# A change to a kernel

A Trainium2 kernel in raw Bass. Each change is traced through the code before it is run; then its result is given, and at the end why.

## The inputs

The reference program's inputs, by name, type and shape:

~~~text
x: float32 [2, 1024, 256]
ctx_1024: float32 [2, 64, 256]
L0_attn_W_in: float32 [256, 64]
L0_attn_b_in: float32 [64]
L0_attn_W_gate: float32 [256, 256]
L0_attn_b_gate: float32 [256]
L0_attn_W_out: float32 [256, 256]
L0_attn_b_out: float32 [256]
L0_attn_A: float32 [64, 64]
L0_attn_Bm: float32 [64, 64]
L0_attn_C: float32 [256, 64]
L0_attn_D: float32 [256, 64]
L0_xattn_Wq: float32 [256, 256]
L0_xattn_bq: float32 [256]
L0_xattn_Wk: float32 [256, 256]
L0_xattn_bk: float32 [256]
L0_xattn_Wv: float32 [256, 256]
L0_xattn_bv: float32 [256]
L0_xattn_Wo: float32 [256, 256]
L0_xattn_bo: float32 [256]
L0_ffn_Wr: float32 [256, 8]
L0_ffn_br: float32 [8]
L0_ffn_W_up: float32 [4, 256, 682]
L0_ffn_b_up: float32 [4, 682]
L0_ffn_W_down: float32 [8, 682, 256]
L0_ffn_b_down: float32 [8, 256]
~~~

## The kernel

This version passes the check below. Parts that the changes do not touch are left out, as marked.

~~~python
from contextlib import ExitStack
import concourse.bass as bass
from concourse import mybir
def decoder_block(
    nc, x, ctx, w_in, b_in, w_gate, b_gate, w_out, b_out, a_mat, b_mat, c_mat, d_mat,
    wq, bq, wk, bk, wv, bv, wo, bo, wr, br, w_up, b_up, w_down, b_down, out,
):
    F32, F32R, BF16 = mybir.dt.float32, mybir.dt.float32r, mybir.dt.bfloat16
    F16 = mybir.dt.float16
    I32, U32 = mybir.dt.int32, mybir.dt.uint32
    ALU, ACT, AX = mybir.AluOpType, mybir.ActivationFunctionType, mybir.AxisListType
    B, T, D = x.shape
    P = 128
    KC = D // P
    TOK = B * T
    L = 8
    CH = T // L
    NT = TOK // P
    NB = 4
    BLK = TOK // NB
    TPB = BLK // P
    NS = w_in.shape[1]
    SE = ctx.shape[1]
    DK = 16
    HD = D // DK
    PR = HD // 2
    E = wr.shape[1]
# ... lines 28 to 35 left out
    RW = D + E
# ... lines 37 to 47 left out
    with es:
# ... lines 49 to 53 left out
        def place(name, shape, dt, at=None):
# ... lines 55 to 67 left out
        ident = place("ident", [P, P], F32)
        ones_f = place("ones_f", [P, P], F32)
        ones_r = place("ones_r", [P, P], F32R)
        ones_b = place("ones_b", [P, P], BF16)
# ... lines 72 to 74 left out
        pidx = place("pidx", [P, 1], I32)
        pbits = place("pbits", [P, 8], I32)
        pf = place("pf", [P, 8], F32)
        col_i = place("col_i", [P, P], I32)
        col_f = place("col_f", [P, P], F32)
        colm_i = place("colm_i", [P, P], I32)
        col7_f = place("col7_f", [P, P], F32)
        half_mask = place("half_mask", [P, 2], F32)
        mask_hi3 = place("mask_hi3", [P, 8], F32)
# ... lines 84 to 120 left out
        X = place("X", [P, NT, RW], F32)
        PHASE3 = top[0]
        b_out_all = place("b_out_all", [P, D], F32)
# ... lines 124 to 144 left out
        W1 = place("W1", [P, D], F32)
# ... lines 146 to 148 left out
        ATT = place("ATT", [P, TPB, D], F32)
        ATH = place("ATH", [P, 2, KC, P], F32R)
        ATL = place("ATL", [P, 2, KC, P], F32R)
        PW = place("PW", [NS, L + 1, NS], F32, offset_of["ATT"])
# ... lines 153 to 165 left out
        win_s = staged("win_s", [P, KC, P])
# ... lines 167 to 170 left out
        ab_s = staged("ab_s", [P, NS])
        mx_s = staged("mx_s", [P, P])
        cd_s = staged("cd_s", [P, KC, P])
        cdt_s = staged("cdt_s", [P, D])
        ctx_s = staged("ctx_s", [P, D])
        ctd_s = staged("ctd_s", [P, KC, B, 2, SE])
# ... lines 177 to 237 left out
        bank = [es.enter_context(nc.psum_tensor(f"bank{k}", [P, 512], F32)) for k in range(8)]
        step_table = bank[7][:, 256:256 + 8 * ROUNDS].rearrange("p (r j) -> p r j", j=8)
        high_part = bank[7][:, 384:385].bitcast(I32)
        ident_e = bank[7][:, 392:392 + E]
        def sem(name):
            return es.enter_context(nc.semaphore(name))
        filled = [sem(f"filled{k}") for k in range(8)]
        moved = [sem(f"moved{k}") for k in range(8)]
# ... lines 246 to 261 left out
        def product(name, k):
            turn_of[name] = (k, uses[k])
            uses[k] += 1
        POWERS = [1 << k for k in range(9)]
        def xt_products(n):
# ... lines 267 to 273 stand in the diff
            product(("u", n), 2 + n % 2)
            product(("pw", POWERS[n]), 4)
# ... lines 276 to 282 stand in the diff
        GATE_UNITS = {-1: (4, 5), 2: (6,), 3: (7,)}
        GATE_BANKS = (2, 3, 2, 4, 2, 3, 4, 5)
        Y_BANKS = ((2, 3), (2, 3), (4, 5), (4, 5))
# ... lines 286 to 381 left out
        def bank_of(name):
            return bank[turn_of[name][0]]
        def wait_filled(eng, name):
            k, u = turn_of[name]
            eng.wait_ge(filled[k], u + 1)
        def wait_moved(eng, name):
            k, u = turn_of[name]
            eng.wait_ge(moved[k], u + 1)
# ... lines 390 to 393 left out
        def phase2_over(eng):
            wait_moved(eng, ("lgt", NB - 1))
        def sem_filled(name):
            return filled[turn_of[name][0]]
        def sem_moved(name):
            return moved[turn_of[name][0]]
        x_in = [sem(f"x_in{n}") for n in range(NB)]
        ab_in, cd_in, win_in, wg_in, wout_in, wq_in, wo_in = [
            sem(n) for n in ("ab_in", "cd_in", "win_in", "wg_in", "wout_in", "wq_in", "wo_in")]
# ... lines 403 to 408 stand in the diff
        xh_made, xb_added = sem("xh_made"), sem("xb_added")
        tw1_made = sem("tw1_made")
        h_start = sem("h_start")
# ... lines 412 to 443 left out
        dve_step, act_step, pool_step = sem("dve_step"), sem("act_step"), sem("pool_step")
        def chain(eng, s):
            count = [0]
            def link(ins):
                count[0] += 1
                ins.then_inc(s, 1)
                eng.wait_ge(s, count[0])
# ... lines 451 to 453 left out
            return ap.rearrange("(b c j) d -> c b j d", b=B, c=CH)
        @block.sync
        def _(sp):
# ... lines 457 to 467 stand in the diff
            with nc.allow_non_contiguous_dma(reason="short bias columns"):
                sp.dma_start(b_gate_c[:], b_gate.rearrange("(c p) -> p c", p=P)).then_inc(bias1_in, 16)
                sp.dma_start(b_out_all[:], b_out.rearrange("(a n) -> a n", a=1).to_broadcast([P, D]))\
                    .then_inc(bias1_in, 16)
                sp.dma_start(bq_c[:], bq.rearrange("(c p) -> p c", p=P)).then_inc(bias1_in, 16)
                sp.dma_start(ctx_s[:], ctx.rearrange("b s d -> (b s) d")).then_inc(kv_in, 16)
                sp.dma_start(wk_s[:], wk.rearrange("(c p) n -> p c n", p=P)).then_inc(kv_in, 16)
                sp.dma_start(wv_s[:], wv.rearrange("(c p) n -> p c n", p=P)).then_inc(kv_in, 16)
                sp.dma_start(bk_c[:], bk.rearrange("(c p) -> p c", p=P)).then_inc(kv_in, 16)
                sp.dma_start(bv_all[:], bv.rearrange("(a n) -> a n", a=1).to_broadcast([P, D])).then_inc(kv_in, 16)
# ... lines 478 to 480 left out
            with nc.allow_non_contiguous_dma(reason="short bias columns"):
                sp.dma_start(bo_all[:], bo.rearrange("(a n) -> a n", a=1).to_broadcast([P, D]))\
                    .then_inc(bias2_in, 16)
                sp.dma_start(br_all[:], br.rearrange("(a n) -> a n", a=1).to_broadcast([P, E]))\
# ... lines 485 to 503 left out
            for n in range(NB):
# ... lines 505 to 509 left out
                else:
                    sp.wait_ge(ks_in, KS_IN)
                    sp.wait_ge(km_made, 4)
                    sp.wait_ge(w_lo, 3)
# ... lines 514 to 520 left out
                sp.dma_start(QS[KQ:P, r, 2:PR, :].bitcast(F32),
                             NMT[0:32, r:r + 1, :].to_broadcast([32, PR - 2, BLK]).bitcast(F32))\
# ... lines 523 to 533 left out
            def load_down(e):
# ... lines 535 to 544 left out
                sp.dma_start(WDR[3 * FR:P, e % 2, FC - 1, :], b_down[e:e + 1, :].to_broadcast([2, D]))\
# ... lines 546 to 550 left out
            for b in range(B):
                sp.dma_start(by_tiles(summed)[:, b], X[:, NT // B * b:NT // B * (b + 1), 0:D]).then_inc(summed_out, 16)
            sp.wait_ge(routed_made, 1)
            for b in range(B):
                sp.dma_start(by_tiles(routed)[:, b], X[:, NT // B * b:NT // B * (b + 1), :]).then_inc(routed_out, 16)
# ... lines 556 to 571 left out
                sp.dma_start(os_[:, 2 * q:2 * q + 2, :], Y[:, 2 * q:2 * q + 2, :]).then_inc(y_out, 16)
            sp.wait_ge(y_out, 8 * NT)
            sp.wait_ge(summed_out, 16 * B)
            sp.wait_ge(routed_out, 16 * B)
# ... lines 576 to 586 stand in the diff
            pool.wait_ge(mx_made, 1)
            link(pool.memset(HU[0:NS, :].rearrange("p (b i c) -> p b i c", b=B, i=L)[:, :, 0, :], 0.0))
            pool.memset(HS[:, :, 0:1], 0.0).then_inc(starts_zero, 1)
            pool.wait_ge(starts_zero, 1)
            link(pool.memset(neg_half[:], -0.5))
            link(pool.iota(pidx[:], pattern=[[0, 1]], base=0, channel_multiplier=1))
            link(pool.iota(col_i[:], pattern=[[1, P]], base=0, channel_multiplier=0))
# ... lines 594 to 598 left out
                    link(pool.memset(first[:, h, j:j + 1], value))
            link(pool.memset(low_count[:], 0.0))
            link(pool.memset(low_count[:, 2:3], (P * NT - 2 * TOP + TOP) / 16.0))
            link(pool.memset(reset_g[:], 1.0))
# ... lines 603 to 609 stand in the diff
            pool.wait_ge(pool_consts, 1)
            pool.memset(VB[:], 0.0).then_inc(vb_init, 1)
            pool.wait_ge(vb_init, 1)
# ... lines 613 to 624 stand in the diff
                                        pattern=[[-4, PR], [-1, 2], [0, SE]], channel_multiplier=1))
            pool.tensor_copy(SEL[:], sel_s[:].rearrange("p j h k -> p j (h k)")).then_inc(sel_made, 1)
            pool.wait_ge(sel_made, 1)
            link(pool.tensor_copy(row_f[:], pidx[:]))
# ... lines 629 to 631 left out
            link(pool.tensor_copy(stack_one[:, 0:1], edge[:, 2:3]))
            link(pool.tensor_tensor(stack_low[:, 0:1], edge[:, 0:1], edge[:, 1:2], ALU.subtract))
            link(pool.tensor_tensor(stack_low[:, 1:2], edge[:, 1:2], edge[:, 2:3], ALU.subtract))
            link(pool.tensor_tensor(stack_low[:, 1:2], stack_low[:, 1:2], edge[:, 3:4], ALU.add))
# ... lines 636 to 641 stand in the diff
                for b in range(B):
                    pool.tensor_tensor(
                        KM[:, b, c], kt_s[:, c, b * SE:(b + 1) * SE].unsqueeze(1).to_broadcast([P, HD // KC, SE]),
                        mask_hi3[:].unsqueeze(2).to_broadcast([P, HD // KC, SE]), ALU.mult).then_inc(km_made, 1)
# ... lines 646 to 650 left out
            def scale(k, width=1, shifted=True):
                at = slice(k, k + width)
                pool.wait_ge(ln_var, k + width)
                link(pool.tensor_scalar(var_eps[:, at].unsqueeze(2), mean_var[:, at, 1:2], EPS, None, ALU.add))
# ... lines 655 to 660 left out
            for g in UNITS:
# ... lines 662 to 664 left out
                if n is not None:
# ... lines 666 to 668 left out
                    xs = X[:, TPB * n:TPB * (n + 1), 0:D]
                    pool.tensor_tensor(xs, xs, bo_all[:].unsqueeze(1).to_broadcast([P, TPB, D]), ALU.add)\
                        .then_inc(bo_added, 1)
                if live(g, "z2"):
# ... lines 673 to 675 left out
                    if t < BY_POOL:
                        pool.tensor_scalar(X[:, t, 0:D], X[:, t, 0:D], mean_var[:, k, 0:1], rstd[:, k:k + 1],
# ... lines 678 to 684 left out
            def down_low(e):
# ... lines 686 to 693 left out
                pool.tensor_tensor(WDL[:, e % 3, FC - 1], last, WDH[:, e % 3, FC - 1].bitcast(F32), ALU.add)\
# ... lines 695 to 707 left out
            for e in range(E):
                if e:
                    pool.wait_ge(scattered[e - 1], 32)
                for h in range(2):
                    wait_moved(pool, ("dn", e, h))
                    pool.indirect_dma_start(
                        summed, bass.IndirectOffsetOnAxis(ap=idx[:, 2 * e + h:2 * e + h + 1].bitcast(U32), axis=0),
                        OUT[:, (2 * e + h) % 4, :], None, compute_op=ALU.add).then_inc(scattered[e], 16)
# ... lines 716 to 718 left out
                scale(2 * NT + 4 * q, 4, shifted=False)
        @block.scalar
        def _(act):
            link = chain(act, act_step)
# ... lines 723 to 728 stand in the diff
                act.activation(w[0][:], src[:], ACT.Copy).then_inc(w_hi, 1)
            whole(WIN, win_s, win_in)
            def x_high(n):
                for c in range(KC):
                    wait_filled(act, ("xt", n, c))
                    act.activation(XH[:, n, c], bank_of(("xt", n, c))[:], ACT.Copy).then_inc(xh_made, 1)
            x_high(0)
            for n in range(NB):
                if n + 1 < NB:
# ... lines 738 to 741 left out
                act.activation(HU[NS:P, n * BLK:(n + 1) * BLK], bank_of(("u", n))[NS:P, :], ACT.Identity,
                               bias=b_in_c[NS:P, :]).then_inc(sem_moved(("u", n)), 1)
                m = POWERS[n]
                wait_filled(act, ("tw", m))
# ... lines 746 to 753 stand in the diff
                wait_filled(act, ("gate", g))
                act.activation(G[:, n, c], bank_of(("gate", g))[:], ACT.Sigmoid,
                               bias=b_gate_c[:, c:c + 1]).then_inc(sem_moved(("gate", g)), 1)
            for i in range(L):
                if POWER_AT.get(i, 256) < 256:
                    m = POWER_AT[i]
                    wait_filled(act, ("tw", m))
# ... lines 761 to 766 stand in the diff
            act.wait_ge(kv_in, 80)
            act.wait_ge(head_masks, 1)
            for k in range(len(LEVELS)):
# ... lines 770 to 772 left out
                if k in KT_AT:
                    c = KT_AT[k]
                    wait_filled(act, ("kt", c))
                    act.activation(kt_s[:, c], bank[c][:, 0:B * SE], ACT.Identity, bias=bk_c[:, c:c + 1])\
                        .then_inc(moved[c], 1)
                if k == 2:
                    wait_moved(act, ("kt", 0))
                    wait_moved(act, ("kt", 1))
                    got = kt_s[:].rearrange("p c (b s) -> p c b s", b=B)
                    for h in range(2):
                        act.activation(kf_s[:, :, :, h, :], got, ACT.Copy, scale=half_mask[:, h:h + 1])\
                            .then_inc(kf_made, 1)
                if k == 3:
                    act.wait_ge(kf_made, 2)
                    act.activation(kh_s[:], kf_s[:], ACT.Copy).then_inc(kh_made, 1)
            gate_out(3)
            def normalise(which, t):
                k = norm_at[which, t]
                act.wait_ge(*((ln_scale, t + 1) if which == 1 else (ln3_shift, t // 4 + 1)))
                r = Y[:, t, :] if which == 3 else X[:, t, 0:D]
# ... lines 793 to 806 left out
            for g in UNITS:
                n = block_of(g, "x1t")
                if n is not None:
                    for c in range(KC):
# ... lines 811 to 814 left out
                        act.activation(X1[n][:, c], bank[c][:], ACT.Copy).then_inc(moved[c], 1)
# ... lines 816 to 819 left out
                for half in range(2):
# ... lines 821 to 823 left out
                    if half == 0 and block_of(g, "nmt") is not None:
# ... lines 825 to 828 left out
                        if n == 0:
                            act.wait_ge(ks_in, KS_IN)
                            act.wait_ge(km_made, 4)
                            act.wait_ge(w_lo, 3)
                        elif n >= 2:
                            wait_filled(act, ("sc", n - 2, 1))
                        act.activation(QS[KQ:P, n % 2, 0, :], bank[0][0:32, :], ACT.Copy).then_inc(qm_made, 1)
                        act.activation(NMT[0:32, n % 2, :], bank[0][0:32, :], ACT.Copy).then_inc(moved[0], 1)
# ... lines 837 to 848 left out
                if live(g, "att"):
# ... lines 850 to 853 left out
                    act.activation(ATH[:, t % 2], bank_of(("att", t))[:, 0:D], ACT.Copy).then_inc(ath_made, 1)
                n = batch_of(g, 0)
                if n is not None:
# ... lines 857 to 859 left out
                    act.activation(LGT[:], bank_of(("lg", n))[:, 0:P], ACT.Copy).then_inc(sem_moved(("lg", n)), 1)
# ... lines 861 to 871 left out
            act.activation(X[:, :, D:RW], S2[:], ACT.Copy).then_inc(routed_made, 1)
# ... lines 873 to 883 left out
            def up_high(g, part=None):
# ... lines 885 to 890 left out
                if part is None:
                    act.activation(WUH[:, g % 2], WUR[:, g % 2], ACT.Copy).then_inc(wu_hi, 1)
# ... lines 893 to 917 left out
            def middle_high(e, p):
# ... lines 919 to 930 left out
                if p < FPAIRS - 1:
                    act.activation(MH[:, e % 4, 2 * p:2 * p + 2], mid, ACT.Copy).then_inc(mh_made, 1)
                else:
                    act.activation(MH[:, e % 4, FC - 2], mid[:, 0], ACT.Copy)
                    act.activation(MH[:, e % 4, FC - 1], mid[:, 1], ACT.Identity, bias=stack_one[:, 0:1],
                                   scale=stack_sign[:, 0:1]).then_inc(mh_made, 1)
            for step in expert_steps:
                e = step[1]
                if step[0] == "gt":
# ... lines 940 to 942 left out
                    act.activation(FTH[:, e % 4], bank_of(step)[:, :].rearrange("p (c n) -> p c n", c=KC), ACT.Copy)\
# ... lines 944 to 954 left out
        def _(pe):
            order = [0] * 8
            def turn(name):
                k, u = turn_of[name]
                assert order[k] == u, name
                order[k] += 1
                if u:
                    pe.wait_ge(moved[k], u)
                return bank[k]
# ... lines 964 to 972 left out
            def keep_busy(b, n):
                for _ in range(n):
                    pe.matmul(bank[b][:, :], ones_b[:], ones_b[:].unsqueeze(1).to_broadcast([P, 4, P]),
                              start=True, stop=True)
            ALLP = slice(None)
            def power(m):
                l = POWERS.index(m)
                o = turn(("pw", m))
# ... lines 981 to 985 left out
                rhs = PW[:, 1:m + 1, :] if m < L else (PW[:, L, :] if m == L else PB[:, l - 4, :])
                own = PW[:, m, :] if m <= L else PB[:, l - 4, :]
                pe.matmul(o[0:NS, 0:width * NS], TW[:, l, :], rhs, start=True, stop=True).then_inc(filled[4], 1)
                if m < 256:
                    o = turn(("tw", m))
                    pe.matmul(o[0:NS, 0:NS], own, TW[:, l, :], start=True, stop=True).then_inc(filled[5], 1)
            def x_transposed(n):
                pe.wait_ge(x_in[n], 16)
                for c in range(KC):
                    o = turn(("xt", n, c))
# ... lines 996 to 1010 stand in the diff
                wait_moved(pe, ("xt", n, 0))
                wait_moved(pe, ("xt", n, 1))
                split_matmuls(o[:, :], [
# ... lines 1014 to 1038 stand in the diff
                o = turn(("gate", g)) if half == 0 else bank_of(("gate", g))
                c = half
                for a, b in ((0, 0), (0, 1), (1, 0)):
                    last = pe.matmul(o[:, :], WG[a][:, c, m * P:(m + 1) * P], (XH, XL)[b][:, n, c],
                                     start=(half == 0 and (a, b) == (0, 0)), stop=(half == 1 and (a, b) == (1, 0)))
                if half == 1:
                    last.then_inc(sem_filled(("gate", g)), 1)
            for i in range(L):
                o = turn(("step", i))
                if i:
# ... lines 1049 to 1054 stand in the diff
                    power(POWER_AT[i])
            for k, d in enumerate(LEVELS):
                o = turn(("carry", k))
                if k:
# ... lines 1059 to 1062 left out
                own = PW[:, L, :] if k == 0 else PB[:, k - 1, :]
                pe.matmul(o[0:NS, 0:B * (CH - d)], own, HS[:, :, 1:1 + CH - d], start=True, stop=True)\
# ... lines 1065 to 1067 left out
                if k in KT_AT:
                    m = KT_AT[k]
                    o = turn(("kt", m))
                    wait_moved(pe, "ctx")
                    for c in range(KC):
                        last = pe.matmul(o[:, 0:B * SE], wk_s[:, c, m * P:(m + 1) * P], ctd_s[:, c, :, 0, :],
                                         start=(c == 0), stop=(c == KC - 1))
                    last.then_inc(filled[m], 1)
                if k in V_AT:
                    b = V_AT[k]
                    o = turn(("v", b))
                    for c in range(KC):
                        last = pe.matmul(o[:, 0:D], ctd_s[:, c, b].rearrange("p r s -> p (r s)"), wv_s[:, c, :],
                                         start=(c == 0), stop=(c == KC - 1))
                    last.then_inc(filled[4 + b], 1)
            wait_moved(pe, ("carry", len(LEVELS) - 1))
            for q in range(4):
                o = turn(("cor", q))
                for i in range(2 * q, 2 * q + 2):
                    if i:
                        last = pe.matmul(o[0:NS, (i % 2) * B * CH:(i % 2 + 1) * B * CH], PW[:, i, :], HS[:, :, 0:CH],
                                         start=True, stop=True)
                last.then_inc(sem_filled(("cor", q)), 1)
            wait_moved(pe, "w1")
            pe.wait_ge(w_lo, 3)
            pe.wait_ge(wout_in, 16)
            pe.wait_ge(wq_in, 16)
            def state_output(n):
# ... lines 1096 to 1098 left out
                for c in range(KC):
                    o = turn(("y", n, c))
                    pe.matmul(o[:, :], W1[:, c * P:(c + 1) * P], HU[:, n * BLK:(n + 1) * BLK], start=True, stop=True)\
# ... lines 1102 to 1106 left out
            def mixer_out(t):
                n, s = t // TPB, t % TPB
                o = turn(("z1", t))
# ... lines 1110 to 1115 left out
            def transposed(n):
                pe.wait_ge(ln1_out, TPB * (n + 1))
                for c in range(KC):
# ... lines 1119 to 1121 left out
                    last.then_inc(filled[c], 1)
# ... lines 1123 to 1139 left out
            def maxima_transposed(n):
# ... lines 1141 to 1145 left out
                last.then_inc(filled[0], 1)
# ... lines 1147 to 1190 left out
            def logits(n):
                if n == 0:
                    pe.wait_ge(bias2_in, 16 * (6 + NG))
                    pe.wait_ge(pool_consts, 1)
# ... lines 1195 to 1201 left out
            def logits_transposed(n):
                o = turn(("lgt", n))
                wait_moved(pe, ("lg", n))
                pe.transpose(o[:, 0:P], LGT[:], ident[:]).then_inc(sem_filled(("lgt", n)), 1)
# ... lines 1206 to 1241 left out
            pe.transpose(o[:, 0:P], S2[:].rearrange("p t e -> p (t e)"), ident[:]).then_inc(filled[0], 1)
# ... lines 1243 to 1252 left out
            pe.matmul(o[:, 0:E], ones_f[:], rt[:], start=True, stop=True).then_inc(filled[3], 1)
# ... lines 1254 to 1259 left out
            pe.matmul(o[:, 0:P], ident_b[:], flat(cxg), start=False, stop=True).then_inc(filled[4], 1)
# ... lines 1261 to 1266 left out
            pe.matmul(o[:, 0:P], ones_b[:], rows_g, start=False, stop=True).then_inc(filled[5], 1)
# ... lines 1268 to 1273 left out
            last.then_inc(filled[6], 1)
            pe.wait_ge(lh_made, 1)
            o = turn("idx")
            pe.matmul(o[:, 0:16], lh[:].rearrange("p a l -> p (a l)"), mask_16[:], start=True, stop=True)\
                .then_inc(filled[7], 1)
            def tokens(e):
                o = turn(("gt", e))
                pe.wait_ge(gathered[e], 32)
                for c in range(KC):
                    for h in range(2):
                        last = pe.transpose(o[:, (2 * c + h) * P:(2 * c + h + 1) * P],
                                            XG[:, 2 * e + h, c * P:(c + 1) * P], ident[:])
                last.then_inc(sem_filled(("gt", e)), 1)
            def up(e, p):
# ... lines 1288 to 1293 left out
                o = turn(("up", e, p))
# ... lines 1295 to 1301 left out
            def down(e):
                pe.wait_ge(wd_hi, e + 1)
                wait_down_low(pe, e)
                for h, p in ((0, 0), (1, 0), (0, 1), (0, 2), (1, 1), (1, 2)):
                    o = turn(("dn", e, h)) if p == 0 else bank_of(("dn", e, h))
# ... lines 1307 to 1309 left out
                    for f in range(2 * p, 2 * p + 2):
# ... lines 1311 to 1314 left out
                        else:
                            pe.matmul(o[:, 0:D], ML[:, e % 4, f, cols], WDL[:, e % 3, f], start=False, stop=True)\
                                .then_inc(filled[3 + h], 1)
            wait_moved(pe, "st")
            wait_moved(pe, "idx")
            keep_busy(0, 12)
# ... lines 1321 to 1323 left out
        def _(dve):
            link = chain(dve, dve_step)
            def low(w, src, n):
                dve.wait_ge(w_hi, n)
                dve.tensor_tensor(w[1][:], src[:], w[0][:].bitcast(F32), ALU.subtract).then_inc(w_lo, 1)
            low(WIN, win_s, 1)
            def x_low(n):
                for c in range(KC):
# ... lines 1332 to 1358 stand in the diff
                    for k, (sh, m) in ((2, (0, 7)), (4, (3, 7)), (5, (6, 1))):
                        dve.tensor_scalar(pbits[:, k:k + 1], pidx[:], sh, m, ALU.logical_shift_right,
                                          ALU.bitwise_and)
                    dve.tensor_scalar(colm_i[:], col_i[:], 7, None, ALU.bitwise_and)
                    dve.tensor_scalar(col8_i[:], col_i[:], 3, None, ALU.logical_shift_right)
                    link(dve.tensor_copy(pf[:, 6:7], pidx[:]))
                if part == 1:
                    dve.tensor_copy(pf[:, 2:3], pbits[:, 2:3])
                    dve.tensor_copy(pf[:, 4:6], pbits[:, 4:6])
                    link(dve.tensor_copy(ident_b[:], ident[:]))
                if part == 3:
                    for b in range(B):
                        dve.tensor_scalar(chunk_start[:, b:b + 1], pf[:, 6:7], float(L), float(b * T), ALU.mult,
                                          ALU.add)
                    dve.tensor_scalar(pf[:, 1:2], pf[:, 2:3], 2.0, pf[:, 5:6], ALU.mult, ALU.add)
                    link(dve.tensor_copy(col7_f[:], colm_i[:]))
                if part == 2:
                    link(dve.tensor_copy(step_f[:], tok_i[:]))
                    for b in range(B):
                        at = slice(b * NT // B, (b + 1) * NT // B)
                        dve.tensor_scalar(token_f[:, at], step_f[:, at], chunk_start[:, b:b + 1], None, ALU.add)
                if part == 4:
                    dve.tensor_copy(digit_b[:], col8_i[:].rearrange("p (s e) -> p s e", e=E))
                    dve.tensor_scalar(mask_own[:], col_f[:, 0:E], pf[:, 2:3], None, ALU.is_equal)
                    dve.tensor_scalar(same_expert[:], col7_f[:], pf[:, 2:3], None, ALU.is_equal)
                    dve.tensor_scalar(before_b[:], col_f[:], pf[:, 6:7], None, ALU.is_gt)
                if part == 5:
                    dve.tensor_scalar(mask_lo3[:], col_f[:, 0:8], pf[:, 4:5], None, ALU.is_equal)
                    dve.tensor_scalar(mask_16[:], col_f[:, 0:16], pf[:, 1:2], None, ALU.is_equal)
                if part >= 6:
                    a, b, sh = ((1, 2, 2), (2, 4, 4), (4, 8, 8), (8, ROUNDS, 16))[part - 6]
                    link(dve.tensor_scalar(steps[:, a:b, :], steps[:, 0:b - a, :], 2.0 ** -sh, None, ALU.mult))
                if part == 9:
                    dve.tensor_scalar(junk_m[:], col_f[:, 0:1], 0.0, None, ALU.mult).then_inc(masks_made, 1)
# ... lines 1393 to 1408 stand in the diff
                wait_filled(dve, name)
                got = bank_of(name)[0:NS, 0:B * CH].rearrange("p (b c) -> p b c", b=B)
                dst = hu4[:, :, i + 1, :] if i + 1 < L else HS[:, :, 1:CH + 1]
                dve.tensor_copy(dst, got).then_inc(sem_moved(name), 1)
                if i in POWER_AT:
                    wait_filled(dve, ("pw", POWER_AT[i]))
                    dve.tensor_copy(PB[:, i, :], bank[4][0:NS, 0:NS]).then_inc(moved[4], 1)
                between_steps(i)
            for k, d in enumerate(LEVELS):
# ... lines 1418 to 1423 left out
                dve.tensor_tensor(HS[:, :, 1 + d:CH + 1], HS[:, :, 1 + d:CH + 1],
                                  bank_of(name)[0:NS, 0:B * (CH - d)].rearrange("p (b c) -> p b c", b=B), ALU.add)\
                    .then_inc(sem_moved(name), 1)
                if k in V_AT:
# ... lines 1428 to 1430 left out
                    dve.wait_ge(kv_in, 80)
                    got, bias = [w.rearrange("p (j h d) -> p j h d", j=PR, h=2) for w in (bank[4 + b][:, 0:D], bv_all[:])]
                    dve.tensor_tensor(VB[0:SE, b, :, 0, 0:DK], got[0:SE, :, 0, :], bias[0:SE, :, 0, :], ALU.add)\
                        .then_inc(vb_made, 1)
                    dve.tensor_tensor(VB[SE:P, b, :, 1, 0:DK], got[SE:P, :, 1, :], bias[SE:P, :, 1, :], ALU.add)\
                        .then_inc(moved[4 + b], 1)
            wait_moved(dve, ("carry", len(LEVELS) - 1))
            dve.tensor_copy(hu4[:, :, 0, :], HS[:, :, 0:CH]).then_inc(h_start, 1)
            for q in range(4):
# ... lines 1440 to 1443 left out
                got = bank_of(name)[0:NS, :].rearrange("p (i b c) -> p b i c", i=2, b=B)[:, :, i0:, :]
                dve.tensor_tensor(to, to, got, ALU.add).then_inc(sem_moved(name), 1)
# ... lines 1446 to 1453 left out
            def add(which, t, name):
                if t % TPB == 0:
                    dve.wait_ge(xb_added if which == 1 else bo_added, t // TPB + 1)
                wait_filled(dve, name)
                r = X[:, t, 0:D]
                dve.tensor_tensor(r, bank_of(name)[:, 0:D], r, ALU.add).then_inc(sem_moved(name), 1)
            def statistics(which, t, name):
                wait_moved(dve, name)
                k = norm_at[which, t]
                dve.bn_stats(bn6[:, k, :], X[:, t, 0:D]).then_inc(ln_stats, 1)
# ... lines 1464 to 1490 left out
            def inverse_sums(t):
                wait_filled(dve, ("pv", t))
                dve.reciprocal(REC[:, t % 2, :].unsqueeze(2), weighted_sums(t)[:, :, DK:DK + 1]).then_inc(rec_made, 1)
# ... lines 1494 to 1500 left out
            for g in UNITS:
# ... lines 1502 to 1518 left out
                if n is not None:
# ... lines 1520 to 1522 left out
                    got = bank_of(("lgt", n))[:, 0:P].rearrange("p (s e) -> p s e", s=TPB)[:, :, 0:E]
# ... lines 1524 to 1575 left out
            for r in range(ROUNDS):
# ... lines 1577 to 1583 left out
                if r == 0:
                    dve.tensor_scalar(bits[:, 1], found, 0xFFFF, None, ALU.bitwise_and).then_inc(moved[0], 1)
# ... lines 1586 to 1615 left out
            dve.tensor_tensor(ge[:], probs, limit, ALU.is_ge).then_inc(moved[3], 1)
# ... lines 1617 to 1624 left out
            dve.tensor_tensor(flat(sl[0]), bank[4][:, 0:P], flat(gt), ALU.mult).then_inc(moved[4], 1)
            wait_filled(dve, "pe")
            dve.tensor_tensor(flat(sl[1]), bank[5][:, 0:P], flat(eq), ALU.mult).then_inc(moved[5], 1)
# ... lines 1628 to 1649 left out
            dve.tensor_tensor(ym[:], bank[6][:, 0:P].rearrange("p (s e) -> p s e", e=E),
                              mask_own[:].unsqueeze(1).to_broadcast([P, 16, E]), ALU.mult).then_inc(moved[6], 1)
            wait_moved(dve, "ids")
            link(dve.tensor_reduce(lk[:], ym[:], AX.X, ALU.add))
            dve.tensor_tensor(lh[:], lk[:].unsqueeze(1).to_broadcast([P, 8, 16]),
                              mask_lo3[:].unsqueeze(2).to_broadcast([P, 8, 16]), ALU.mult).then_inc(lh_made, 1)
            wait_filled(dve, "idx")
            dve.tensor_copy(idx[:], bank[7][:, 0:16]).then_inc(moved[7], 1)
            dve.wait_ge(stack_masks, 1)
            def experts_out(e):
                for h in range(2):
# ... lines 1661 to 1664 left out
                    dve.tensor_scalar(OUT[:, s % 4, :], bank[3 + h][:, 0:D], XG[:, s, D + e:D + e + 1], None,
                                      ALU.mult).then_inc(moved[3 + h], 1)
# ... lines 1667 to 1703 left out
            for q in range(NT // 4 + 1):
# ... lines 1705 to 1711 left out
                if q:
                    k = 2 * NT + 4 * (q - 1)
                    dve.wait_ge(ln_pool, 2 * NT + q)
                    dve.scalar_tensor_tensor(shift[:, k:k + 4].unsqueeze(2), mean_var[:, k:k + 4, 0:1], -1.0,
                                             rstd[:, k:k + 4].unsqueeze(2), ALU.mult, ALU.mult).then_inc(ln3_shift, 1)
# ... lines 1717 to 1736 left out
~~~

## The check

Each version is built for the chip and then run in the instruction-level simulator with its race detector on. The run must end, and the outputs must be finite and agree with the reference within bounds. A version can fail by a data race, a semaphore race, a deadlock, NaN or inf, wrong values, a read of memory that it has not written, or a refusal by the build. The simulator fills memory that was never written with NaN and refuses most reads of bytes that still belong to an earlier tile. The race detector takes semaphore waits and drains, with what follows from them, as order. Queue order serves between TensorE's matmuls and transposes, except in the row-tile case below; on another engine it does not order a compute instruction's write after an earlier compute instruction's read, whatever the distance. It also counts as data races, when nothing orders them, two engines on one PSUM bank and 32-partition quadrant, reads included; two matmuls from different row tiles of one tiling mode into one bank and quadrant; and two Pool instructions in which different Q7 cores both read or both write the same 16 partitions, the cores being counted from each operand's start partition. A wait on an engine's compute instruction covers its earlier compute instructions. Most reads of SBUF or PSUM bytes last written under another tensor's name are refused, padding included.

## Change 1, to the kernel above

~~~diff
--- before.py
+++ after.py
@@ -267,7 +267,7 @@
             for c in range(KC):
                 product(("xt", n, c), 6 * (n % 2) + c)
         xt_products(0)
-        product("ab", 6)
+        product("ab", 3)
         for n in range(NB):
             if n + 1 < NB:
                 xt_products(n + 1)
@@ -276,7 +276,7 @@
             product(("tw", POWERS[n]), 5)
         product("cd", 0)
         product("ctx", 1)
-        product("w1", 7)
+        product("w1", 3)
         STEP_GATES = {0: [(0, 0)], 6: [(0, 1)], 7: [(1, 0)]}
         CARRY_GATES = {4: [(1, 1)], 5: [(2, 0)], 6: [(2, 1)]}
         TABLES_AT = {19: (0, 1), 20: (3, 2), 21: (4,), 22: (5, 6), 23: (7, 8), 24: (9,)}
@@ -403,6 +403,7 @@
         b_in_in = sem("b_in_in")
         kv_in, bias1_in, bias2_in = sem("kv_in"), sem("bias1_in"), sem("bias2_in")
         ident_made, pool_consts = sem("ident_made"), sem("pool_consts")
+        ones_made = sem("ones_made")
         head_masks, masks_made = sem("head_masks"), sem("masks_made")
         win_zero, mx_made, starts_zero = sem("win_zero"), sem("mx_made"), sem("starts_zero")
         w_hi, w_lo = sem("w_hi"), sem("w_lo")
@@ -457,11 +458,9 @@
             xr = by_tiles(x.rearrange("b t d -> (b t) d"))
             for n in range(NB):
                 b, j0 = n // 2, (n % 2) * TPB
+                if n == 2:
+                    sp.wait_ge(x_in[0], 16)
                 sp.dma_start(X[:, TPB * n:TPB * (n + 1), 0:D], xr[:, b, j0:j0 + TPB, :]).then_inc(x_in[n], 16)
-                if n == 0:
-                    sp.dma_start(ab_s[0:NS, :], a_mat).then_inc(ab_in, 16)
-                    sp.dma_start(ab_s[NS:P, :], b_mat).then_inc(ab_in, 16)
-                    sp.dma_start(PW[:, 1, :], a_mat).then_inc(ab_in, 16)
             sp.dma_start(cd_s[:, :, 0:NS], c_mat.rearrange("(c p) n -> p c n", p=P)).then_inc(cd_in, 16)
             sp.dma_start(cd_s[:, :, NS:P], d_mat.rearrange("(c p) n -> p c n", p=P)).then_inc(cd_in, 16)
             sp.dma_start(wg_s[:], w_gate.rearrange("(c p) n -> p c n", p=P)).then_inc(wg_in, 16)
@@ -576,11 +575,11 @@
         @block.gpsimd
         def _(pool):
             link = chain(pool, pool_step)
+            pool.memset(win_s[:, :, 0:NS], 0.0).then_inc(win_zero, 1)
+            pool.memset(ones_b[:], 1.0).then_inc(ones_made, 1)
             link(pool.memset(ident[:], 0.0))
             pool.affine_select(out=ident[:], in_=ident[:], compare_op=ALU.not_equal, fill=1.0,
                                base=0, pattern=[[-1, P]], channel_multiplier=1).then_inc(ident_made, 1)
-            pool.memset(win_s[:, :, 0:NS], 0.0).then_inc(win_zero, 1)
-            pool.wait_ge(win_zero, 1)
             link(pool.memset(mx_s[NS:P, 0:NS], 0.0))
             pool.wait_ge(ident_made, 1)
             pool.tensor_copy(mx_s[NS:P, NS:P], ident[NS:P, NS:P]).then_inc(mx_made, 1)
@@ -603,7 +602,6 @@
             link(pool.memset(reset_g[:, :, 0:1], 0.0))
             link(pool.memset(reset_e[:], 1.0))
             link(pool.memset(reset_e[:, :, 0:1], 0.0))
-            link(pool.memset(ones_b[:], 1.0))
             link(pool.memset(wr_s[:, :, E:32], 0.0))
             link(pool.memset(ones_r[:].bitcast(F32), 1.0))
             pool.memset(ones_f[:], 1.0).then_inc(pool_consts, 1)
@@ -613,12 +611,6 @@
             link(pool.memset(VB[0:SE, :, :, 0, DK:DK + 1], 1.0))
             pool.memset(VB[SE:P, :, :, 1, DK:DK + 1], 1.0).then_inc(vb_init, 1)
             pool.wait_ge(vb_init, 2)
-            pool.wait_ge(bias1_in, 16 * 3)
-            for n in range(NB):
-                wait_filled(pool, ("xt", n, KC - 1))
-                xs = X[:, TPB * n:TPB * (n + 1), 0:D]
-                pool.tensor_tensor(xs, xs, b_out_all[:].unsqueeze(1).to_broadcast([P, TPB, D]), ALU.add)\
-                    .then_inc(xb_added, 1)
             link(pool.memset(sel_s[:], 0.0))
             for base in (0, -2):
                 link(pool.affine_select(out=sel_s[:], in_=sel_s[:], compare_op=ALU.not_equal, fill=1.0, base=base,
@@ -636,6 +628,13 @@
             link(pool.tensor_scalar(stack_sign[:], stack_low[:], -2.0, 1.0, ALU.mult, ALU.add))
             pool.tensor_tensor(stack_sign[:, 0:1], stack_sign[:, 0:1], edge[:, 2:3], ALU.subtract)\
                 .then_inc(stack_masks, 1)
+            pool.wait_ge(w_lo, 3)
+            pool.wait_ge(bias1_in, 16 * 3)
+            for n in range(NB):
+                wait_filled(pool, ("xt", n, KC - 1))
+                xs = X[:, TPB * n:TPB * (n + 1), 0:D]
+                pool.tensor_tensor(xs, xs, b_out_all[:].unsqueeze(1).to_broadcast([P, TPB, D]), ALU.add)\
+                    .then_inc(xb_added, 1)
             pool.wait_ge(head_masks, 1)
             for c in range(KC):
                 wait_moved(pool, ("kt", c))
@@ -723,6 +722,9 @@
             with nc.allow_non_contiguous_dma(reason="short bias columns"):
                 act.wait_ge(win_zero, 1)
                 act.dma_start(win_s[:, :, NS:P], w_in.rearrange("(c p) n -> p c n", p=P)).then_inc(win_in, 16)
+                act.dma_start(ab_s[0:NS, :], a_mat).then_inc(ab_in, 16)
+                act.dma_start(ab_s[NS:P, :], b_mat).then_inc(ab_in, 16)
+                act.dma_start(PW[:, 1, :], a_mat).then_inc(ab_in, 16)
                 act.dma_start(b_in_c[NS:P, :], b_in.rearrange("(p a) -> p a", a=1)).then_inc(b_in_in, 16)
             def whole(w, src, arrived):
                 act.wait_ge(arrived, 16)
@@ -746,8 +748,6 @@
                 act.activation(TW[:, n + 1, :], bank[5][0:NS, 0:NS], ACT.Copy).then_inc(moved[5], 1)
                 if n == 1:
                     whole(WG, wg_s, wg_in)
-            wait_filled(act, "w1")
-            act.activation(W1[:], bank[7][:, 0:D], ACT.Copy).then_inc(moved[7], 1)
             whole(WO, wo_s, wo_in)
             def gate_out(g):
                 n, c = g // 2, g % 2
@@ -761,6 +761,17 @@
                     act.activation(TW[:, 4 + i, :], bank[5][0:NS, 0:NS], ACT.Copy).then_inc(moved[5], 1)
                 if i == 0:
                     act.wait_ge(bias1_in, 16 * 3)
+                if i == 1:
+                    wait_filled(act, "cd")
+                    act.activation(cdt_s[:], bank[0][:, 0:D], ACT.Copy).then_inc(moved[0], 1)
+                    wait_filled(act, "ctx")
+                    for c in range(KC):
+                        got = bank[1][:, c * P:(c + 1) * P].rearrange("p (b s) -> p b s", b=B)
+                        last = act.activation(ctd_s[:, c], got.unsqueeze(2).to_broadcast([P, B, 2, SE]), ACT.Copy)
+                    last.then_inc(moved[1], 1)
+                if i == 4:
+                    wait_filled(act, "w1")
+                    act.activation(W1[:], bank[3][:, 0:D], ACT.Copy).then_inc(moved[3], 1)
                 for q, half in STEP_GATES.get(i, ()):
                     if half == 1:
                         gate_out(q)
@@ -996,15 +1007,17 @@
                     for s in range(TPB):
                         last = pe.transpose(o[:, s * P:(s + 1) * P], X[:, TPB * n + s, c * P:(c + 1) * P], ident[:])
                     last.then_inc(sem_filled(("xt", n, c)), 1)
+            pe.wait_ge(ones_made, 1)
+            keep_busy(4, 9)
             pe.wait_ge(ident_made, 1)
             x_transposed(0)
-            pe.wait_ge(ab_in, 48)
-            o = turn("ab")
-            pe.transpose(o[0:NS, 0:P], ab_s[:, :], ident[:]).then_inc(filled[6], 1)
             for n in range(NB):
                 if n + 1 < NB:
                     x_transposed(n + 1)
                 if n == 0:
+                    pe.wait_ge(ab_in, 48)
+                    o = turn("ab")
+                    pe.transpose(o[0:NS, 0:P], ab_s[:, :], ident[:]).then_inc(filled[3], 1)
                     pe.wait_ge(w_hi, 1)
                     pe.wait_ge(w_lo, 1)
                 o = turn(("u", n))
@@ -1014,25 +1027,25 @@
                     (both(WIN, ALLP, c, ALLP), (XH[:, n, c], XL[:, n, c])) for c in range(KC)
                 ]).then_inc(sem_filled(("u", n)), 1)
                 power(POWERS[n])
-            pe.wait_ge(cd_in, 32)
-            o = turn("cd")
-            for c in range(KC):
-                last = pe.transpose(o[:, c * P:(c + 1) * P], cd_s[:, c, :], ident[:])
-            last.then_inc(filled[0], 1)
-            pe.wait_ge(kv_in, 80)
-            o = turn("ctx")
-            for c in range(KC):
-                last = pe.transpose(o[:, c * P:(c + 1) * P], ctx_s[:, c * P:(c + 1) * P], ident[:])
-            last.then_inc(filled[1], 1)
-            o = turn("w1")
-            wait_moved(pe, "cd")
-            pe.wait_ge(mx_made, 1)
-            pe.matmul(o[:, 0:D], mx_s[:], cdt_s[:], start=True, stop=True).then_inc(filled[7], 1)
+            def scan_constants():
+                pe.wait_ge(cd_in, 32)
+                o = turn("cd")
+                for c in range(KC):
+                    last = pe.transpose(o[:, c * P:(c + 1) * P], cd_s[:, c, :], ident[:])
+                last.then_inc(filled[0], 1)
+                pe.wait_ge(kv_in, 80)
+                o = turn("ctx")
+                for c in range(KC):
+                    last = pe.transpose(o[:, c * P:(c + 1) * P], ctx_s[:, c * P:(c + 1) * P], ident[:])
+                last.then_inc(filled[1], 1)
+            def output_weight():
+                o = turn("w1")
+                wait_moved(pe, "cd")
+                pe.wait_ge(mx_made, 1)
+                pe.matmul(o[:, 0:D], mx_s[:], cdt_s[:], start=True, stop=True).then_inc(filled[3], 1)
             hu4 = HU[:].rearrange("p (b i c) -> p b i c", b=B, i=L)
             for n in range(NB):
                 wait_moved(pe, ("u", n))
-            pe.wait_ge(w_hi, 2)
-            pe.wait_ge(w_lo, 2)
             pe.wait_ge(starts_zero, 1)
             def gate_half(g, half):
                 n, m = g // 2, g % 2
@@ -1049,6 +1062,13 @@
                     wait_moved(pe, ("step", i - 1))
                 pe.matmul(o[0:NS, 0:B * CH], ab_s[:], hu4[:, :, i, :], start=True, stop=True)\
                     .then_inc(sem_filled(("step", i)), 1)
+                if i == 0:
+                    pe.wait_ge(w_hi, 2)
+                    pe.wait_ge(w_lo, 2)
+                if i == 1:
+                    scan_constants()
+                if i == 3:
+                    output_weight()
                 for q, half in STEP_GATES.get(i, ()):
                     gate_half(q, half)
                 if i in POWER_AT:
@@ -1332,27 +1352,32 @@
                     dve.wait_ge(xh_made, KC * n + c + 1)
                     dve.tensor_tensor(XL[:, n, c], bank_of(("xt", n, c))[:], XH[:, n, c].bitcast(F32), ALU.subtract)\
                         .then_inc(sem_moved(("xt", n, c)), 1)
+            def head_rows():
+                dve.wait_ge(pool_consts, 1)
+                dve.tensor_scalar(pbits[:, 0:1], pidx[:], 4, 1, ALU.logical_shift_right, ALU.bitwise_and)
+                dve.tensor_scalar(pbits[:, 1:2], pidx[:], 4, None, ALU.logical_shift_right)
+                link(dve.tensor_copy(col_f[:], col_i[:]))
+                link(dve.tensor_copy(pf[:, 0:2], pbits[:, 0:2]))
+                dve.tensor_scalar(half_mask[:, 0:1], pf[:, 0:1], 0.0, None, ALU.is_equal)
+                dve.tensor_scalar(half_mask[:, 1:2], pf[:, 0:1], 1.0, None, ALU.is_equal)
+                dve.tensor_scalar(mask_hi3[:], col_f[:, 0:8], pf[:, 1:2], None, ALU.is_equal)\
+                    .then_inc(head_masks, 1)
             x_low(0)
             wait_filled(dve, "ab")
-            dve.tensor_copy(mx_s[0:NS, :], bank[6][0:NS, 0:P]).then_inc(moved[6], 1)
+            dve.tensor_copy(mx_s[0:NS, :], bank[3][0:NS, 0:P]).then_inc(moved[3], 1)
             wait_moved(dve, "ab")
             dve.tensor_copy(TW[:, 0, :], mx_s[0:NS, 0:NS]).then_inc(tw1_made, 1)
             for n in range(NB):
                 if n + 1 < NB:
                     x_low(n + 1)
+                if n == 1:
+                    head_rows()
                 m = POWERS[n]
                 wait_filled(dve, ("pw", m))
                 width = m if m < L else 1
                 to = PW[:, m + 1:2 * m + 1, :] if m < L else PB[:, 0:1, :]
                 dve.tensor_copy(to, bank[4][0:NS, 0:width * NS].rearrange("p (k n) -> p k n", n=NS))\
                     .then_inc(moved[4], 1)
-            wait_filled(dve, "cd")
-            dve.tensor_copy(cdt_s[:], bank[0][:, 0:D]).then_inc(moved[0], 1)
-            wait_filled(dve, "ctx")
-            for c in range(KC):
-                last = dve.tensor_copy(ctd_s[:, c], bank[1][:, c * P:(c + 1) * P].rearrange("p (b s) -> p b s", b=B)
-                                       .unsqueeze(2).to_broadcast([P, B, 2, SE]))
-            last.then_inc(moved[1], 1)
             low(WG, wg_s, 2)
             def masks(part):
                 if part == 0:
@@ -1393,16 +1418,6 @@
             def between_steps(i):
                 if i == 3:
                     low(WO, wo_s, 3)
-                if i == 5:
-                    dve.wait_ge(pool_consts, 1)
-                    dve.tensor_scalar(pbits[:, 0:1], pidx[:], 4, 1, ALU.logical_shift_right, ALU.bitwise_and)
-                    dve.tensor_scalar(pbits[:, 1:2], pidx[:], 4, None, ALU.logical_shift_right)
-                    link(dve.tensor_copy(col_f[:], col_i[:]))
-                    link(dve.tensor_copy(pf[:, 0:2], pbits[:, 0:2]))
-                    dve.tensor_scalar(half_mask[:, 0:1], pf[:, 0:1], 0.0, None, ALU.is_equal)
-                    dve.tensor_scalar(half_mask[:, 1:2], pf[:, 0:1], 1.0, None, ALU.is_equal)
-                    dve.tensor_scalar(mask_hi3[:], col_f[:, 0:8], pf[:, 1:2], None, ALU.is_equal)\
-                        .then_inc(head_masks, 1)
             hu4 = HU[0:NS, :].rearrange("p (b i c) -> p b i c", b=B, i=L)
             for i in range(L):
                 name = ("step", i)
~~~

### Trace

**1. The hunks.**
- Turn tables: "ab" moves from bank 6 to bank 3, "w1" from bank 7 to bank 3.
- New semaphore `ones_made`.
- SP: waits `x_in[0]` before the X load of n=2. The `ab_s` and `PW[:, 1, :]` loads leave.
- Pool: the `win_s` and `ones_b` memsets come first, and `pool.wait_ge(win_zero, 1)` goes. The `b_out_all` add moves later, behind `w_lo >= 3`.
- ACT: issues the three `ab_in` loads. It takes over the "cd" and "ctx" copies at i=1, and copies W1 from bank 3 at i=4.
- PE: `keep_busy(4, 9)` at the start. "ab" follows `x_transposed(1)`. `scan_constants` runs at i=1, `output_weight` at i=3. The `w_hi`/`w_lo` waits move after step 0.
- DVE: `head_rows` runs at n=1 of the first loop, "ab" is read from bank 3, and the cd/ctx copies leave.

**2. Turn numbers.**
- Bank 3: "ab" is use 0, ("u",1) use 1, ("u",3) use 2, "w1" use 3.
- PE issues them in that order, so the assert holds for these four. ("u",1) waits `moved[3] >= 1`, which DVE's `mx_s` copy raises.
- Do `xt` turns on banks 0 and 6 stay consistent? n=0 and n=2 use banks 0 and 1, n=1 and n=3 use 6 and 7. Bank 6 now starts at ("xt",1,0) with use 0, and no wait is needed.
- "cd" is use 2 of bank 0 and "ctx" use 2 of bank 1.

**3. The assert in `turn`.**
- "w1" is registered before the step loop but issued at i=3. Does another bank-3 product come between?
- Before "w1" at i=3 PE issues steps 0 to 3, "cd", "ctx", gate (0,0), and powers on banks 4 and 5. `GATE_BANKS[0]` is 2, and gate 1 (bank 3) starts at i=7, after "w1".
- In the same way "cd" and "ctx" must precede any step on bank 0 or 1. The banks of ("step", i) are in lines left out, so the printed lines show no violation.

**4. `keep_busy(4, 9)`.**
- It reads `ones_b` after `ones_made`, a [128,128] bf16 stationary and a 4×128 broadcast moving operand, 512 fp32 columns, one bank.
- The next writer of bank 4 is ("pw",1) on the same PE queue. The Trainium skill, "PSUM — Partial Sum Buffer", states that matmuls start and complete in program order.
- `pw` has K = NS = 64 against K = 128, a different tiling mode, so the row-tile rule is not met. It uses `start=True`.
- DVE's read waits `filled[4]` on the later matmul, which covers the nine.

**5. Pool start.**
- The removed `win_zero` wait ordered the memset before later Pool work. `link(pool.memset(ident...))` follows both new memsets, and waiting on it covers them.
- `win_s`, `ones_b` and `ident` are separate tensors, and each memset starts at partition 0, so each core stays on its own partitions.
- Later readers of `ones_b` wait `pool_consts`, raised after that link.

**6. The `ab_in` loads on ACT.** Three increments of 16 and one wait for 48, so no partial count is used. PE's `power(1)` reads `PW[:, 1, :]` after that wait. SP's new wait on `x_in[0]` is met by its own first DMA.

**7. Start-up deadlock?**
- PE: xt0, xt1, ab, then it waits `w_hi` 1 and `w_lo` 1.
- ACT: `whole(WIN)`, `x_high(0)`, `x_high(1)`.
- DVE: `low(WIN)`, `x_low(0)`, the "ab" copy, `x_low(1)`. "ab" needs only `ones_made`, `x_in[0]`, `x_in[1]`, `ab_in` and `ident_made`, none from DVE.
- `head_rows` waits `pool_consts`. Pool's path has `pool.wait_ge(mx_made, 1)`, raised by Pool's own copy, with no engine downstream of DVE in the printed lines. This chain resolves.

**8. `head_rows` early.**
- It reads `pidx` and `col_i`, covered by `pool_consts`. The first link covers the `pbits` writes, the second the `pf` write.
- `masks` part 3 rewrites `pf[:, 1:2]`, which the `mask_hi3` instruction reads. Links come between: `masks` part 0 ends in one, as does part 1, and `TABLES_AT` runs both before part 3.
- These tensors are placed before `PHASE3`, in their own bytes.

**9. Step loop between PE and ACT.**
- PE i=1: "cd" waits `moved[0] >= 2` from `x_low(2)`, plus `cd_in` and `kv_in` from SP.
- ACT i=1 first handles ("tw", `POWER_AT[1]`). PE issues that power after `scan_constants`, without waiting for ACT's cd copy.
- PE i=3 waits "cd" moved, from ACT i=1. ACT i=4 waits "w1" filled, from PE i=3.
- PE's next bank-3 turn, gate 1 at i=7, waits `moved[3] >= 4` from ACT i=4. No cycle forms.
- Are `moved[0]`, `moved[1]` and `moved[3]` raised in order? Each increment follows a `filled` wait, whose turn waited for the previous `moved`. One increment alone meets each value.

**10. ACT copies.** The source is fp32 PSUM with a pattern [P, B, 2, SE], three free dimensions. ACT is the only reader of banks 0, 1 and 3 in those turns. `ctd_s` is read after `wait_moved(pe, "ctx")`, which waits on the last copy and covers c=0. `wk_s` and `wv_s` follow `kv_in >= 80`, waited on at i=1.

**11. Step 0 before the weight waits.** Its operands are `ab_s` and `HU`, covered by `ab_in`, the ("u",n) waits and `starts_zero`. The first reader of `WG`, `gate_half(0,0)`, follows the moved waits.

**12. The moved add.**
- `w_lo >= 3` comes from `low(WO)` at DVE i=3, which waits `w_hi` 3 from `whole(WO)` ahead of ACT's loop. That is now free of "w1".
- Of what Pool raises before it, `vb_init` keeps its place, and `sel_made` and `stack_masks` come earlier, not later.
- `km_made` follows the add. It is awaited in later phases beside `w_lo >= 3`.
- The write to X waits ("xt", n, 1) filled, and the read waits `xb_added`. PE waited `x_in[n]` before that transpose.
- All `w_lo` increments come from DVE in queue order.

**13. Aliases.**
- The `staged` tensors share bytes with tensors placed in lines left out.
- `cdt_s`, `ctd_s` and W1 are written later than before, with their readers still waiting.
- The `sel_s`, `SEL` and `edge` work on Pool loses its position behind `bias1_in` and the xt waits. If those bytes overlay early staging, a race follows, but the placement is not printed.

**14. Weighing.** No printed line yields a fault. The riskiest new access is `keep_busy` on bank 4, closed by PE order and the `filled[4]` wait. Next is the ACT copy of bank 3, closed by `wait_filled(act, "w1")` and the next turn's wait on `moved[3]`. The remaining risk is in the unprinted step banks and the staging overlay. The forecast is a pass.

Verdict before the run: it passes the check (chance of passing: 70 in 100).

### Result

The version failed with a data race.

~~~text
RaceCondition: Serialization hazard (Pool instruction with Q7 core 4 writing SBUF partitions 64-79 then Pool instruction with Q7 core 0 writing SBUF partitions 64-79): the earlier instruction is Pool instruction #9 and engine Pool is only synchronized with Pool instructions through #7 when the current instruction issues; two Q7 cores both reading, or both writing, the same 16 SBUF partitions at the same time can corrupt data and hang the Pool engine (seen on trn2 hardware). Make the Pool engine wait for the earlier instruction's completion before it issues the current one.
Earlier instruction:
I-458 :  PL TensorScalarAffineSelect out=[dt.float32@ident_49_set:[[128, 128], [1, 128]]] in=[R[Pool_val_1065353216_459], dt.float32@ident_49_set:[[128, 128], [1, 128]]] base=0 pattern=[[-1, 128]] channel_multiplier=1 compare_op=AluOpType.not_equal fill_value=nan  update:S[ident_made]++1
Current instruction:
I-461 :  PL Memset out=[dt.float32@mx_s_149_set+8192:[[128, 64], [1, 64]]] mode=Const constant=0  update:S[pool_step]++1
~~~

## Trying a fix

The message names two Pool instructions. The earlier, #9, is the `affine_select` on `ident`: it starts at partition 0, so core 4 writes partitions 64-79. The current one is the memset of `mx_s[NS:P, 0:NS]`: its offset 8192 is row 64 of 128 columns, so core 0 writes 64-79. Pool is synchronized only through #7, the `ident` memset that `link` waits for. The kernel before the change issued the `win_s` memset after the `affine_select` and waited on `win_zero`, which covered both. The change moved that memset to the front and dropped `pool.wait_ge(win_zero, 1)`; putting the old wait back would no longer cover #9. `pool.wait_ge(ident_made, 1)` stands one line too late. A repair needs it before the `mx_s` memset. The other moved Pool instructions printed here start at partition 0, beside neighbours that do too.

~~~diff
--- before.py
+++ after.py
@@ -581,6 +581,6 @@
             pool.affine_select(out=ident[:], in_=ident[:], compare_op=ALU.not_equal, fill=1.0,
                                base=0, pattern=[[-1, P]], channel_multiplier=1).then_inc(ident_made, 1)
+            pool.wait_ge(ident_made, 1)
             link(pool.memset(mx_s[NS:P, 0:NS], 0.0))
-            pool.wait_ge(ident_made, 1)
             pool.tensor_copy(mx_s[NS:P, NS:P], ident[NS:P, NS:P]).then_inc(mx_made, 1)
             pool.wait_ge(mx_made, 1)
~~~

The wait on `ident_made` now completes the `affine_select` before core 0 writes rows 64-79 of `mx_s`, and it still precedes the copy that reads `ident`. Only that instruction raises the semaphore, so no count changes and no cycle can form. The run stopped early, so a second fault may be hidden, in the ACT copies of banks 0, 1 and 3 or in staged bytes placed by lines left out. The printed orders there hold, which favours a pass. Chance of passing: 80 in 100.

The patched version passed the check.

The pass confirms that the wait on `ident_made`, placed above the `mx_s` memset, closes the race, and that no second fault trips the check; the patched version was not run on a chip. It is a cure: the `affine_select` is complete before the memset issues. The patch gives up only the overlap of these two Pool instructions, which the kernel before the change did not have either. All of the change's own moves stay.

## Why change 1 failed

The deciding rule comes from the check: two Pool instructions race, when nothing orders them, if different Q7 cores both read or both write the same 16 partitions, the cores being counted from each operand's start partition. The tensors need not overlap. Here both write.

The Trainium skill, "GPSIMD Engine Reference", agrees that consecutive Pool instructions are no barrier between cores.

On a chip, by the message, such a pair can corrupt data and hang the Pool engine, as seen on trn2.

The trace in hindsight. Step 5 went wrong: "The removed `win_zero` wait ordered the memset before later Pool work." That sentence is true but incomplete: it names only the instruction that increments `win_zero`. The wait also covered the `affine_select` issued just before.

The step then noted "each memset starts at partition 0", true of `win_s`, `ones_b` and `ident`, and stopped at the `ident` link. It never visited the next pair, `affine_select(out=ident[:], ...)` and `link(pool.memset(mx_s[NS:P, 0:NS], 0.0))`, which stand one after the other once the lines that the diff removes between them are gone. The memset starts at partition NS, which step 4 had already taken as 64, and `link` waits only after its own instruction.

Step 14's "No printed line yields a fault" is therefore false. So are its choice of `keep_busy` on bank 4 as the riskiest new access and its claim that the remaining risk is in the unprinted step banks and the staging overlay: the fault lay in printed Pool lines that it did not list.

To carry over. When a Pool instruction and its wait are moved or removed, list every earlier Pool instruction that the wait covered and compare the start partitions in each pair that is now left without a wait. Two Pool instructions in which different Q7 cores, counted from each operand's start partition, both read or both write the same 16 partitions need a completion wait or an explicit drain between them, even on different tensors.
